# A change to a kernel

A Trainium2 kernel in raw Bass. Each change is traced through the code before it is run; then its result is given, and at the end why.

## The inputs

The reference program's inputs, by name, type and shape:

~~~text
L0_attn_x: float32 [4, 256, 256]
L0_attn_Wq: float32 [256, 2048]
L0_attn_bq: float32 [2048]
L0_attn_Wk: float32 [256, 2048]
L0_attn_bk: float32 [2048]
L0_attn_Wv: float32 [256, 2048]
L0_attn_bv: float32 [2048]
L0_attn_Wo: float32 [2048, 256]
L0_attn_bo: float32 [256]
L0_ffn_gate_w: float32 [8, 256]
L0_ffn_shared_wg: float32 [352, 256]
L0_ffn_shared_wu: float32 [352, 256]
L0_ffn_shared_wd: float32 [256, 352]
L0_ffn_exp_wg: float32 [8, 176, 256]
L0_ffn_exp_wu: float32 [8, 176, 256]
L0_ffn_exp_wd: float32 [8, 256, 176]
L1_attn_qkv_w: float32 [3072, 256]
L1_attn_qkv_b: float32 [3072]
L1_attn_out_w: float32 [256, 2048]
L1_attn_out_b: float32 [256]
L1_attn_sinks: float32 [32]
L1_ffn_gate_w: float32 [16, 256]
L1_ffn_gate_b: float32 [16]
L1_ffn_w1: float32 [16, 176, 256]
L1_ffn_b1: float32 [16, 176]
L1_ffn_w2: float32 [16, 256, 176]
L1_ffn_b2: float32 [16, 256]
L1_ffn_w3: float32 [16, 176, 256]
L1_ffn_b3: float32 [16, 176]
L1_ffn_ws1: float32 [352, 256]
L1_ffn_bs1: float32 [352]
L1_ffn_ws2: float32 [256, 352]
L1_ffn_bs2: float32 [256]
L1_ffn_ws3: float32 [352, 256]
L1_ffn_bs3: float32 [352]
~~~

## The kernel

This version passes the check below. Parts that the changes do not touch are left out, as marked.

~~~python
import math
from contextlib import ExitStack
import concourse.bass as bass
import numpy as np
from concourse import mybir
F32 = mybir.dt.float32
F32R = mybir.dt.float32r
BF16 = mybir.dt.bfloat16
ALU = mybir.AluOpType
ACT = mybir.ActivationFunctionType
AX = mybir.AxisListType
P = 128
B, T, D = 4, 256, 256
TOK = B * T
NT = TOK // P
KD = D // P
HALF = TOK // 2
H0, DH0 = 16, 128
G1, M1, DH1 = 8, 4, 64
WINDOW = 128
FF = 176
E = (8, 16)
TOPK = (2, 6)
NJ = tuple(-(-(e + 2) * FF // P) for e in E)
ROUTE_SCALE0 = 2.5
EPS = 1e-5
SCALE0 = 1.0 / math.sqrt(DH0)
MASKED = -1e30
PAD = -1e30
CHOSEN = 1e30
WQ, WKV, WOC, WFF, WQKV = 512, 1024, 1024, 896, 768
SEL, DOWN = 2 * D, 2 * D + P
QKV1 = (M1 + 2) * DH1
QK1 = (M1 + 1) * DH1
UNITS = 8
# ... lines 36 to 38 left out
AT_OUT = (AT_KV0 + N_KV0, AT_KV0 + N_KV0 + N_OUT + NJ[0] + N_QKV1)
AT_FF = (AT_OUT[0] + N_OUT, AT_OUT[1] + N_OUT)
AT_QKV1 = AT_FF[0] + NJ[0]
LOGITS = (4, 0)
assert all(n % 2 == 0 for n in (AT_KV0, *AT_OUT, *AT_FF, AT_QKV1))
def program(nc, x, wq0, wkv0, bq0, bk0, bv0, wo, bo, wff, b1, b3, b2, gates, gate_b,
            wqkv1, bqkv1, sinks, rope_cos, rope_sin, out):
    with ExitStack() as ctx:
        def sb(name, shape, dt=F32):
            return ctx.enter_context(nc.sbuf_tensor(name, shape, dt))
        sems = {}
        def sem(name):
            if name not in sems:
                sems[name] = ctx.enter_context(nc.semaphore(name))
            return sems[name]
        xres = sb("xres", [P, NT, D])
        xt_hi = sb("xt_hi", [P, KD, TOK], F32R)
        xt_lo = sb("xt_lo", [P, KD, TOK], F32R)
# ... lines 57 to 85 left out
        rstd = sb("rstd", [P, NT])
        lg = sb("lg", [P, NT, E[1]])
        val = sb("val", [P, NT, E[1] + 8])
        rep = sb("rep", [P, NT, E[1] + 8])
        top8 = sb("top8", [P, NT, 8])
        red = sb("red", [P, 4, NT])
        prob = sb("prob", [P, NT, E[1]])
        cw = sb("cw", [P, NT, E[1]])
        cw_s = sb("cw_s", [P, NT, P], F32R)
        negmax = sb("negmax", [P, 2, 2, 2])
        rsum = sb("rsum", [P, 2, 2, 2])
        rinv = sb("rinv", [P, 2, 2, 2])
        sink_d = sb("sink_d", [P, 2, 2, 2])
        sink_e = sb("sink_e", [P, 2, 2, 2])
        den = sb("den", [P, 2, 2, 2])
        vp = sb("vp", [P, NT, 3 * DH1])
        def group(**tiles):
            with ExitStack() as some:
                return [some.enter_context(nc.sbuf_tensor(n, shape, dt)) for n, (shape, dt) in tiles.items()]
        kt0, v0, qs, prb1, pt1 = group(
            kt0=([P, 2, TOK], F32), v0=([P, NT, 2 * DH0], F32), qs=([P, 2, T], F32),
            prb1=([P, 2, 1, 3 * P], F32), pt1=([P, 2, 1, 3 * P], F32))
        prb2, pt2, kt1, qt1, qkb, ra, rb, qks = group(
            prb2=([P, 2, 2, 3 * P], F32), pt2=([P, 2, 2, 3 * P], F32), kt1=([P, 2, 2, T], F32R),
            qt1=([P, 2, M1, T], F32R), qkb=([P, 2, QK1], F32), ra=([P, 2, QK1], F32), rb=([P, 2, QK1], F32),
            qks=([P, 2, M1 + 2, P], F32R))
        with nc.sbuf_tensor("xn", [P, NT, D], F32) as xn, nc.sbuf_tensor("lg_t", [P, TOK], F32) as lg_t, \
                nc.sbuf_tensor("s_t", [P, KD, TOK], F32) as s_t:
            _, o_sp = group(behind=([P, 8 * P], F32), o_sp=([P, 2, 2, TOK], F32R))
            o_hi = [o_sp[:, 1 - slot, 0, :] for slot in (0, 1)]
            o_lo = [o_sp[:, 1 - slot, 1, :] for slot in (0, 1)]
            sg, hf, hw, h_hi, h_lo = group(
                sg=([P, 2, HALF], F32), hf=([P, 2, HALF], F32), hw=([P, 2, HALF], F32),
                h_hi=([P, 2, HALF], F32R), h_lo=([P, 2, HALF], F32R))
        prb, pt = {1: prb1, 2: prb2}, {1: pt1, 2: pt2}
        ps = ctx.enter_context(nc.psum_tensor("ps", [P, 8, 512], F32))
        s_x, s_out = sem("x_in"), sem("out_written")
        s_first, s_small = sem("first_small_in"), sem("small_in")
        w_in = [sem("w_in0"), sem("w_in1")]
        w_half, w_split, w_used = sem("w_half"), sem("w_split"), sem("w_used")
        w_rest = sem("w_rest")
        NFIRST, NSMALL = 4, 14
        def wait_apart(eng, semaphore, value):
            eng.wait_ge(semaphore, value)
            eng.sem_inc(sem("waits_apart"), 1)
        def load_chunk(sp, src, n_static, n, slot, width):
            if n_static is None or n_static >= 2:
                sp.wait_ge(w_split, n - 1)
            sp.dma_start(raw[:, slot, 0:width], src).then_inc(w_in[slot], 16)
        def split_chunk(pool, n_static, n, pair, slot, width, hi_only=0):
            pool.wait_ge(w_in[slot], pair * 16 + 16)
            if n_static is None or n_static >= 2:
                wait_apart(pool, w_used, n - 1)
            nc.gpsimd.tensor_copy(w_hi[:, slot, 0:width], raw[:, slot, 0:width]).then_inc(w_half, 1)
            pool.wait_ge(w_half, n + 1)
            nc.gpsimd.tensor_tensor(w_lo[:, slot, 0:width - hi_only], raw[:, slot, 0:width - hi_only],
                                    w_hi[:, slot, 0:width - hi_only].bitcast(F32), ALU.subtract).then_inc(w_split, 1)
        def mm3(dst, l_hi, l_lo, r_hi, r_lo, start, stop):
            nc.tensor.matmul(dst, l_hi, r_hi, start=start, stop=False)
            nc.tensor.matmul(dst, l_hi, r_lo, start=False, stop=False)
            return nc.tensor.matmul(dst, l_lo, r_hi, start=False, stop=stop)
        def proj(dst, slot, col, width, stride, half):
            for k in range(KD):
                c = col + k * stride
                last = mm3(dst, w_hi[:, slot, c:c + width], w_lo[:, slot, c:c + width],
                           xt_hi[:, k, half * HALF:(half + 1) * HALF],
                           xt_lo[:, k, half * HALF:(half + 1) * HALF], k == 0, k == KD - 1)
            return last
        def proj_tok(dst, slot, col, width, t):
            for k in range(KD):
                c = col + k * width
                last = mm3(dst, xt_hi[:, k, t * P:(t + 1) * P], xt_lo[:, k, t * P:(t + 1) * P],
                           w_hi[:, slot, c:c + width], w_lo[:, slot, c:c + width], k == 0, k == KD - 1)
            return last
        def score_columns(parts, qt):
            at = qt * (P if parts == 1 else T)
            return slice(at, at + (qt + 1) * P)
        def groups(eng, body):
            body(0, 0, first=True)
            with eng.Fori(0, N_KV0 // 2 - 1) as i:
                body(i * 2 + 1, 1)
                body(i * 2 + 2, 0)
            body(N_KV0 - 1, 1, last=True)
        block = ctx.enter_context(nc.Block())
        @block.sync
        def _(sp):
            x_tiles = x.rearrange("(t p) d -> p t d", p=P)
            sp.dma_start(xres[:, 0:4, :], x_tiles[:, 0:4, :]).then_inc(s_x, 16)
            load_chunk(sp, wq0[0], 0, 0, 0, WQ)
            sp.wait_ge(s_x, 16)
            sp.dma_start(xres[:, 4:8, :], x_tiles[:, 4:8, :]).then_inc(s_x, 16)
            for dst, src in ((bq_c[:], bq0), (gate_f[:, 0, :], gates[0]), (gate_f[:, 1, :], gates[1]), (b2_f[:], b2)):
                sp.dma_start(dst, src).then_inc(s_first, 16)
            load_chunk(sp, wq0[1], 1, 1, 1, WQ)
            for dst, src in ((bk_c[:], bk0), (bv_c[:], bv0), (bo_c[:], bo),
                             (b1_c[0][:], b1[0]), (b1_c[1][:], b1[1]), (b3_c[0][:], b3[0]), (b3_c[1][:], b3[1]),
                             (gate_b_c[:], gate_b.to_broadcast([P, E[1]])),
                             (bqkv_c[:], bqkv1.to_broadcast([P, G1 * QKV1])),
                             (sinks_c[:], sinks.to_broadcast([P, G1 * M1])),
                             (cos_c[:, 0, :], rope_cos[0]), (cos_c[:, 1, :], rope_cos[1]),
                             (sin_c[:, 0, :], rope_sin[0]), (sin_c[:, 1, :], rope_sin[1])):
                sp.dma_start(dst, src).then_inc(s_small, 16)
            def stream(src, at, first, pairs, width, odd=0):
                with sp.Fori(first, pairs) as i:
                    for slot in (0, 1):
                        load_chunk(sp, src[bass.ds(i * 2 + slot, 1)].rearrange("a p n -> (a p) n"),
                                   None, i * 2 + (at + slot), slot, width)
                if odd:
                    load_chunk(sp, src[2 * pairs], None, at + 2 * pairs, 0, width)
            stream(wq0, AT_Q0, 1, N_Q0 // 2, WQ)
            stream(wkv0, AT_KV0, 0, N_KV0 // 2, WKV)
            stream(wo[0], AT_OUT[0], 0, N_OUT // 2, WOC)
            stream(wff[0], AT_FF[0], 0, NJ[0] // 2, WFF)
            stream(wqkv1, AT_QKV1, 0, N_QKV1 // 2, WQKV)
            stream(wo[1], AT_OUT[1], 0, 1, WOC)
            sp.wait_ge(w_rest, 2)
            stream(wo[1], AT_OUT[1], 1, N_OUT // 2, WOC)
            stream(wff[1], AT_FF[1], 0, NJ[1] // 2, WFF, odd=NJ[1] % 2)
            for n in range(4):
                sp.wait_ge(sem("res1"), n + 1)
                sp.dma_start(out.rearrange("(t p) d -> p t d", p=P)[:, 2 * n:2 * n + 2, :],
                             xres[:, 2 * n:2 * n + 2, :]).then_inc(s_out, 16)
            sp.wait_ge(s_out, 64)
        @block.gpsimd
        def _(pool):
            nc.gpsimd.memset(ident[:], 0.0).then_inc(sem("ident"), 1)
            nc.gpsimd.memset(eps_c[:], EPS).then_inc(sem("eps"), 1)
            pool.wait_ge(sem("ident"), 1)
            nc.gpsimd.affine_select(out=ident[:], in_=ident[:], compare_op=ALU.not_equal, fill=1.0,
                                    base=0, pattern=[[-1, P]], channel_multiplier=1).then_inc(sem("ident"), 1)
            split_chunk(pool, 0, 0, 0, 0, WQ)
            pool.wait_ge(s_first, 16 * NFIRST)
            nc.gpsimd.tensor_scalar(bq_s[:], bq_c[:], SCALE0, None, ALU.mult).then_inc(sem("bq_s"), 1)
            nc.gpsimd.tensor_copy(gate_hi[:], gate_f[:]).then_inc(sem("gates"), 1)
            pool.wait_ge(sem("gates"), 1)
            nc.gpsimd.tensor_tensor(gate_lo[:], gate_f[:], gate_hi[:].bitcast(F32), ALU.subtract).then_inc(sem("gates"), 1)
            split_chunk(pool, 1, 1, 0, 1, WQ)
            nc.gpsimd.memset(masks[:], 0.0).then_inc(sem("masks"), 1)
            pool.wait_ge(sem("masks"), 1)
# ... lines 225 to 234 left out
            with pool.Fori(1, N_Q0 // 2) as i:
                for slot in (0, 1):
                    split_chunk(pool, None, i * 2 + slot, i, slot, WQ)
            def split_high(n, pair, slot, width):
                pool.wait_ge(w_in[slot], pair * 16 + 16)
                wait_apart(pool, w_used, n - 1)
                nc.gpsimd.tensor_copy(w_hi[:, slot, 0:width], raw[:, slot, 0:width]).then_inc(w_half, 1)
            def split_low(n, slot, width):
                pool.wait_ge(w_half, n + 1)
                nc.gpsimd.tensor_tensor(w_lo[:, slot, 0:width], raw[:, slot, 0:width],
                                        w_hi[:, slot, 0:width].bitcast(F32), ALU.subtract).then_inc(w_split, 1)
            pool.wait_ge(s_small, 16 * NSMALL)
            pool.wait_ge(w_in[0], AT_KV0 // 2 * 16 + 16)
            pool.wait_ge(w_used, AT_KV0 - 1)
            for part, half, done, n in ((slice(0, 2 * D), sem("first_half"), sem("first_keys"), 1),
                                        (slice(2 * D, WKV), w_half, w_split, AT_KV0 + 1)):
                nc.gpsimd.tensor_copy(w_hi[:, 0, part], raw[:, 0, part]).then_inc(half, 1)
                pool.wait_ge(half, n)
# ... lines 253 to 257 left out
            def heads0(g, par, first=False, last=False):
                for v in range(UNITS):
                    b, hh = v // 2, v % 2
                    if not (first and v < 2):
                        wait_apart(pool, sem("scores1"), g * 8 + (v - 1))
                    nc.gpsimd.tensor_copy(qs[:, v % 2, :], qo[:, bass.ds(g * 2 * T + (b * H0 * T + hh * T), T)])\
                        .then_inc(sem("q_slot"), 1)
                    half = g // 2 if isinstance(g, int) else pool_i[0]
                    if v == 2:
                        split_high(g + (AT_KV0 + 1), half + AT_KV0 // 2 + (1 if par else 0), 1 - par, WKV)
                    if v == 3:
                        split_low(g + (AT_KV0 + 1), 1 - par, WKV)
            pool_i = [None]
            def groups_pool(body):
                body(0, 0, first=True)
                with pool.Fori(0, N_KV0 // 2 - 1) as i:
                    pool_i[0] = i
                    body(i * 2 + 1, 1)
                    pool_i[0] = i + 1
                    body(i * 2 + 2, 0)
                body(N_KV0 - 1, 1, last=True)
            groups_pool(heads0)
            def split_out(l):
                split_chunk(pool, None, AT_OUT[l] + 1, AT_OUT[l] // 2, 1, WOC)
                with pool.Fori(1, N_OUT // 2) as i:
                    for slot in (0, 1):
                        split_chunk(pool, None, i * 2 + (AT_OUT[l] + slot), i + AT_OUT[l] // 2, slot, WOC)
# ... lines 285 to 317 left out
            def rope(g, t):
                N = g * 8 + t
# ... lines 320 to 335 left out
            def heads1(g, par, first=False, last=False):
                for v in range(UNITS):
                    if not (last and v >= 5):
                        rope(g if v < 5 else g + 1, (v + 3) % 8)
                    n, slot = g + (AT_QKV1 + 1), 1 - par
                    part = slice(v % 2 * WQKV // 2, (v % 2 + 1) * WQKV // 2)
                    if v == 0:
                        half = g // 2 if isinstance(g, int) else pool_i[0]
# ... lines 344 to 363 left out
        def _(pe):
            def transpose_norm(l, half):
                for t in range(half * 4, half * 4 + 4):
                    pe.wait_ge(sem(f"xn{l}"), t + 1)
                    for k in range(KD):
                        last = nc.tensor.transpose(ps[:, k + 2 * (t // 4), (t % 4) * P:(t % 4 + 1) * P],
                                                   xn[:, t, k * P:(k + 1) * P], ident[:])
                    if t % 4 == 3:
                        last.then_inc(sem(f"xn_t{l}"), 1)
            def logits(l, half):
                for k in range(KD):
                    g = slice(k * P, (k + 1) * P)
                    r = slice(half * HALF, (half + 1) * HALF)
                    last = mm3(ps[:, LOGITS[l] + half, :], gate_hi[:, l, g], gate_lo[:, l, g],
                               xt_hi[:, k, r], xt_lo[:, k, r], k == 0, k == KD - 1)
                last.then_inc(sem(f"lg{l}"), 1)
            def logits_back(l):
                for half in (0, 1):
                    pe.wait_ge(sem(f"lg_t{l}"), half + 1)
                    for t in range(4):
                        last = nc.tensor.transpose(ps[:, LOGITS[l] + 2 + half, t * P:(t + 1) * P],
                                                   lg_t[:, (half * 4 + t) * P:(half * 4 + t + 1) * P], ident[:])
                    last.then_inc(sem(f"lg_tok{l}"), 1)
            def transposes_of(u, U, parts, bank):
                pe.wait_ge(sem(f"normed{parts}"), U + 1)
                for hh in range(parts):
                    for c in range(3):
                        last = nc.tensor.transpose(ps[:, bank + hh, c * P:(c + 1) * P],
                                                   prb[parts][:, u % 2, hh, c * P:(c + 1) * P], ident[:])
                last.then_inc(sem(f"p_t{parts}"), 1)
            def out_row(l, i, slot, r):
# ... lines 395 to 399 left out
                for m in range(KD):
                    c = r * D + m * P
                    for half in (0, 1):
                        h = slice(half * HALF, (half + 1) * HALF)
                        last = mm3(ps[:, m + 2 * half, :], w_hi[:, slot, c:c + P], w_lo[:, slot, c:c + P],
                                   o_hi[r % 2][:, h], o_lo[r % 2][:, h], False, False)
                last.then_inc(sem(f"o_used{l}") if r < 3 else w_used, 1)
            def out_first(l):
                pe.wait_ge(sem(f"exp{l + 1}"), N_KV0 * UNITS)
                for bank in range(4):
                    if l == 0 and bank == 2:
                        pe.wait_ge(sem("pt1"), N_KV0 * UNITS)
                    nc.tensor.matmul(ps[:, bank, :], zeros_b[:, 0:P], zeros_b[:], start=True, stop=False)
                out_row(l, 0, 0, 0)
# ... lines 414 to 430 left out
                def up(j, slot, half, st, first=False):
                    if half == 0:
                        pe.wait_ge(sem(f"up_split{l}"), j + 1)
                    proj(ps[:, 4 if half == 0 else 7, :], slot, 0, P, P, half).then_inc(sem(f"g{l}"), 1)
                    if not first:
                        pe.wait_ge(sem(f"gu{l}"), st)
                    proj(ps[:, 5, :], slot, 2 * P, P, P, half).then_inc(sem(f"u{l}"), 1)
                    if not first:
                        pe.wait_ge(sem(f"gw{l}"), st)
                    nc.tensor.matmul(ps[:, 6, :], w_hi[:, slot, SEL:DOWN], cw_t[:, half * HALF:(half + 1) * HALF],
                                     start=True, stop=True).then_inc(sem(f"wr{l}"), 1)
                def down(j, slot, half, st, stop=False):
                    if half == 0:
                        pe.wait_ge(w_split, j + (AT_FF[l] + 1))
                    pe.wait_ge(sem(f"h_lo{l}"), st + 1)
                    for m in range(KD):
                        c = DOWN + m * P
                        last = mm3(ps[:, m + 2 * half, :], w_hi[:, slot, c:c + P], w_lo[:, slot, c:c + P],
                                   h_hi[:, half, :], h_lo[:, half, :], False, stop)
                    last.then_inc(w_used if half else sem(f"h_used{l}"), 1)
# ... lines 451 to 454 left out
                pe.wait_ge(sem("b2"), 2)
                pe.wait_ge(sem(f"s_t{l}"), 4)
                for half in (0, 1):
                    for m in range(KD):
                        if l == 1:
                            nc.tensor.matmul(ps[:, m + 2 * half, :], b2_st[:, m * P:(m + 1) * P],
                                             cw_t[:, half * HALF:(half + 1) * HALF], start=True, stop=False)
                        else:
                            nc.tensor.matmul(ps[:, m + 2 * half, :], zeros_b[:, 0:P], zeros_b[:], start=True, stop=False)
                def four(i):
                    for k in (1, 2, 3, 4):
                        st = i * 4 + k
                        jj = k // 2
                        up(i * 2 + jj, jj % 2, k % 2, st)
                        down(i * 2 + (k - 1) // 2, ((k - 1) // 2) % 2, (k - 1) % 2, st - 1)
                with pe.Fori(0, loops) as i:
                    four(i)
                for st in range(4 * loops + 1, steps):
                    up(st // 2, (st // 2) % 2, st % 2, st)
                    down((st - 1) // 2, ((st - 1) // 2) % 2, (st - 1) % 2, st - 1, stop=st - 1 >= steps - 2)
                down(NJ[l] - 1, ((steps - 1) // 2) % 2, 1, steps - 1, stop=True)
            def gate_and_back(l):
                for half in (0, 1):
                    if (l, half) == (0, 1):
                        pe.wait_ge(sem("prod_second"), KD)
                    else:
                        pe.wait_ge(sem(f"prod{l}"), 2 * half + 2)
                    for t in range(4):
                        for m in range(KD):
                            c = (half * 4 + t) * P
                            last = nc.tensor.transpose(ps[:, 4 + half * 2 + t // 2, (t % 2) * D + m * P:(t % 2) * D + (m + 1) * P],
                                                       s_t[:, m, c:c + P], ident[:])
                        if t % 2:
                            last.then_inc(sem(f"prod_t{l}"), 1)
            pe.wait_ge(sem("ident"), 2)
            transpose_norm(0, 0)
            transpose_norm(0, 1)
            def queries(i, first):
                for slot in (0, 1):
                    pe.wait_ge(w_split, i * 2 + (slot + 1))
                    for cc in (0, 1):
                        for half in (0, 1):
                            if first and slot == 0 and cc == 0:
                                pe.wait_ge(sem("xt0"), 2 * half + 2)
                            if not (first and slot == 0):
                                pe.wait_ge(sem("q0_evac_act" if half == 0 else "q0_evac_dve"), i * 4 + (slot * 2 + cc - 1))
                            last = proj(ps[:, cc * 2 + half, :], slot, cc * 2 * P, P, P, half)
                            last.then_inc(w_used if (cc, half) == (1, 1) else sem(f"q0_ps{half}"), 1)
                        if first and (slot, cc) == (0, 0):
                            pe.wait_ge(sem("gates"), 2)
                            logits(0, 0)
                            logits(0, 1)
                        if first and (slot, cc) == (0, 1):
                            logits_back(0)
            queries(0, True)
            with pe.Fori(1, N_Q0 // 2) as i:
                queries(i, False)
            def keys0(g, par, hh, half, n, first=False):
                if not first:
                    pe.wait_ge(sem("k0"), g * 4 + n)
                proj(ps[:, 6, :], par, hh * KD * P, P, P, half).then_inc(sem("k0_ps"), 1)
            def values0(g, par, n, first=False):
                if not first:
                    pe.wait_ge(sem("v0"), g * 4 + n)
                proj_tok(ps[:, 7, 0:T], par, 4 * P, T, 2 * n)
                proj_tok(ps[:, 7, T:2 * T], par, 4 * P, T, 2 * n + 1).then_inc(sem("v0_ps") if n < 3 else w_used, 1)
            def scores0(g, v, first):
                b, hh = v // 2, v % 2
                pe.wait_ge(sem("q_slot"), g * 8 + (v + 1))
                if v in (0, 1, 4, 5):
                    pe.wait_ge(sem("k0"), g * 4 + (1 + hh + v // 4 * 2))
                if not (first and v < 2):
                    pe.wait_ge(sem("exp1"), g * 8 + (v - 1))
                bank = v % 2
                nc.tensor.matmul(ps[:, bank, 0:P], qs[:, bank, 0:P], kt0[:, hh, b * T:b * T + P], start=True, stop=True)
                nc.tensor.matmul(ps[:, bank, P:3 * P], qs[:, bank, P:T], kt0[:, hh, b * T:b * T + T], start=True, stop=True)\
                    .then_inc(sem("scores1"), 1)
            def heads_out0(g, v, first):
                b, hh = v % 8 // 2, v % 2
                pe.wait_ge(sem("pt1"), g * 8 + (v + 1))
                if not (first and v < 2):
                    pe.wait_ge(sem("o_evac1"), g * 8 + (v - 1))
                if hh == 0:
                    pe.wait_ge(sem("v0"), g * 4 + (v // 2 + 1))
                bank = 4 + v % 2
                nc.tensor.matmul(ps[:, bank, 0:T], v0[:, 2 * b, hh * P:(hh + 1) * P], pt1[:, v % 2, 0, 0:T],
                                 start=True, stop=False)
                nc.tensor.matmul(ps[:, bank, P:T], v0[:, 2 * b + 1, hh * P:(hh + 1) * P], pt1[:, v % 2, 0, T:3 * P],
                                 start=False, stop=True).then_inc(sem("o_ps1"), 1)
            def transposed0(g, v, first):
                if not (first and v < 2):
                    pe.wait_ge(sem("pt1"), g * 8 + (v - 1))
                transposes_of(v, g * 8 + v, 1, 2 + v % 2)
# ... lines 548 to 583 left out
            def projected1(g, par, t, first=False):
                if not first:
                    pe.wait_ge(sem("qkv1"), g * 8 + t)
                proj_tok(ps[:, 7, 0:QKV1], par, 0, QKV1, t).then_inc(sem("qkv1_ps") if t < NT - 1 else w_used, 1)
            def transposed_qk(g, t):
                pe.wait_ge(sem("qk_lo"), g * 8 + (t + 1))
                for c in range(M1 + 2):
                    last = nc.tensor.transpose(ps[:, 4 + c // 4, (c % 4) * P:(c % 4 + 1) * P].bitcast(F32R),
                                               qks[:, t % 2, c, :], ident_r[:])
                last.then_inc(sem("qk_t"), 1)
            def scores1(g, v, first):
# ... lines 595 to 599 left out
                for hh in (0, 1):
                    bank = (v % 2) * 2 + hh
                    for qt in (0, 1):
                        at = slice(qt * T, qt * T + T)
                        q = qt1[:, b % 2, 2 * pr + hh, qt * P:(qt + 1) * P]
                        nc.tensor.matmul(ps[:, bank, at], q, kt1[:, b % 2, 0, :], start=True, stop=False)
                        last = nc.tensor.matmul(ps[:, bank, at], q, kt1[:, b % 2, 1, :], start=False, stop=True)
                last.then_inc(sem("scores2"), 1)
            def transposed1(g, v, first, tiles):
                if not (first and v < 1):
                    pe.wait_ge(sem("pt2"), g * 8 + v)
                pe.wait_ge(sem("qk_out"), g * 8 + tiles)
                transposes_of(v, g * 8 + v, 2, 4)
            def heads_out1(g, v, first):
                b = v % 8 // 2
                pe.wait_ge(sem("pt2"), g * 8 + (v + 1))
                if not (first and v < 1):
                    pe.wait_ge(sem("o_evac2"), g * 8 + v)
                for hh in (0, 1):
                    c = slice(DH1 * (1 - hh), DH1 * (1 - hh) + P)
                    nc.tensor.matmul(ps[:, 6, 0:T], vp[:, 2 * b, c], pt2[:, v % 2, hh, 0:T], start=hh == 0, stop=False)
                    last = nc.tensor.matmul(ps[:, 6, P:T], vp[:, 2 * b + 1, c], pt2[:, v % 2, hh, T:3 * P],
                                            start=False, stop=hh == 1)
                last.then_inc(sem("o_ps2"), 1)
# ... lines 624 to 671 left out
        def _(act):
            def load_table(func):
                nc.scalar.activation(warm[:, 1:2], warm[:, 0:1], func)
            def norm(l):
                for half in (0, 1):
                    act.wait_ge(sem(f"mv{l}"), 4 * half + 4)
                    t = slice(4 * half, 4 * half + 4)
                    nc.scalar.activation(std[:, t], mv[:, t, 1], ACT.Sqrt, bias=eps_c[:], scale=1.0).then_inc(sem(f"std{l}"), 1)
                    act.wait_ge(sem(f"xn_t{l}"), half + 1)
                    for k in range(KD):
                        nc.scalar.activation(xt_hi[:, k, half * HALF:(half + 1) * HALF], ps[:, k + 2 * half, :], ACT.Copy)\
                            .then_inc(sem(f"xt_hi{l}"), 1)
            def logits_out(l, half):
                act.wait_ge(sem(f"lg{l}"), half + 1)
                nc.scalar.activation(lg_t[:, half * HALF:(half + 1) * HALF], ps[:, LOGITS[l] + half, :], ACT.Copy)\
                    .then_inc(sem(f"lg_t{l}"), 1)
            def token_logits(l, dst, func, done):
                act.wait_ge(sem(f"lg_tok{l}"), 2)
                for half in (0, 1):
                    nc.scalar.activation(dst[:, half * 4:half * 4 + 4, 0:E[l]],
                                         ps[:, LOGITS[l] + 2 + half, :].rearrange("p (t c) -> p t c", c=P)[:, :, 0:E[l]],
                                         func).then_inc(done, 1)
            def exps(g, u, parts, first, hh=0):
# ... lines 695 to 699 left out
                for qt in (0, 1):
                    c = slice(0, P) if qt == 0 else slice(P, 3 * P)
                    last = nc.scalar.activation(prb[parts][:, u % 2, hh, c], ps[:, bank, score_columns(parts, qt)], ACT.Exp,
                                                bias=negmax[:, u % 2, qt, hh:hh + 1], scale=-1.0,
# ... lines 704 to 708 left out
            def evac_transposed(g, u, parts, bank, first):
                act.wait_ge(sem(f"p_t{parts}"), g * 8 + (u + 1))
                if not (first and u < 2):
                    act.wait_ge(sem(f"o_ps{parts}"), g * 8 + (u - 1))
                nc.scalar.activation(pt[parts][:, u % 2, 0:parts, :], ps[:, bank:bank + parts, 0:3 * P], ACT.Copy)\
                    .then_inc(sem(f"pt{parts}"), 1)
# ... lines 715 to 744 left out
                def silu(j, half, st):
                    if not (isinstance(st, int) and st < 2):
                        act.wait_ge(sem(f"gu{l}"), st - 1)
                    wait_apart(act, sem(f"g{l}"), st + 1)
                    nc.scalar.activation(sg[:, half, :], ps[:, 4 if half == 0 else 7, :], ACT.Silu,
                                         bias=b1_c[l][:, bass.ds(j, 1)], scale=1.0).then_inc(sem(f"silu{l}"), 1)
                def high(j, half, st):
                    act.wait_ge(sem(f"gw{l}"), st + 1)
                    if not (isinstance(st, int) and st < 2):
                        if half:
                            act.wait_ge(w_used, j + AT_FF[l])
                        else:
                            act.wait_ge(sem(f"h_used{l}"), j)
                    nc.scalar.activation(h_hi[:, half, :], hw[:, half, :], ACT.Copy).then_inc(sem(f"h_hi{l}"), 1)
                def four(i, first):
                    for k in range(4):
                        st = k if first else i * 4 + k
                        j = (0 if first else i * 2) + k // 2
                        silu(j, k % 2, st)
                        high(j, k % 2, st)
# ... lines 765 to 781 left out
            def heads(l, i, r):
                if l == 0:
                    return qo[:].rearrange("p (b h t) -> p b h t", b=B, t=T)[:, :, bass.ds(i * 8 + r, 1), :]\
                        .rearrange("p b h t -> p b (h t)")
                return qo[:].rearrange("p (g n) -> p g n", n=TOK)[:, bass.ds(i * 8 + r, 1), :]\
                    .rearrange("p g (b t) -> p (g b) t", b=B)
# ... lines 788 to 793 left out
            def queries(i):
                for c in range(4):
                    act.wait_ge(sem("q0_ps0"), i * 4 + (c + 1))
                    nc.scalar.activation(q_view[:, 0:HALF, bass.ds(i * 4 + c, 1)].rearrange("p t c -> p (t c)"), ps[:, (c % 2) * 2, :],
                                         ACT.Identity, bias=bq_s[:, bass.ds(i * 4 + c, 1)], scale=SCALE0)\
                        .then_inc(sem("q0_evac_act"), 1)
                    if isinstance(i, int) and c == 0:
                        logits_out(0, 0)
                        logits_out(0, 1)
                    if isinstance(i, int) and c == 1:
                        token_logits(0, prob, ACT.Sigmoid, sem("prob0"))
# ... lines 805 to 810 left out
            def keys0(g, hh, half, n):
                wait_apart(act, sem("k0_ps"), g * 4 + (n + 1))
                nc.scalar.activation(kt0[:, hh, half * HALF:(half + 1) * HALF], ps[:, 6, :], ACT.Identity,
                                     bias=bk_c[:, bass.ds((g + n // 4) * 2 + hh, 1)], scale=1.0).then_inc(sem("k0"), 1)
            keys0(0, 0, 0, 0)
            keys0(0, 1, 0, 1)
            def heads0(g, par, first=False, last=False):
                for v in range(UNITS):
                    if not (first and v < 2):
                        evac_transposed(g, v - 2, 1, 2 + v % 2, first)
                    exps(g, v, 1, first)
                    if v in (1, 3):
                        keys0(g, v // 2, 1, 2 + v // 2)
                    if v in (5, 6) and not last:
                        keys0(g, v - 5, 0, 4 + v - 5)
                    if v in (1, 3) and last:
                        high(0, 0, v // 2)
# ... lines 828 to 832 left out
            def qk_high(g, t):
                N = g * 8 + t
                act.wait_ge(sem("rotated"), N + 1)
                if not (isinstance(g, int) and g == 0 and t < 2):
                    act.wait_ge(sem("qk_t"), N - 1)
                nc.scalar.activation(qks[:, t % 2, 0:M1 + 1, 0:DH1], ra[:, t % 2, :].rearrange("p (h d) -> p h d", d=DH1),
                                     ACT.Copy)
                nc.scalar.activation(qks[:, t % 2, M1 + 1, DH1:P], ra[:, t % 2, M1 * DH1:QK1], ACT.Copy)\
                    .then_inc(sem("qk_hi"), 1)
            def qk_out(g, t):
                act.wait_ge(sem("qk_t"), g * 8 + (t + 1))
                at = slice(t % 2 * P, (t % 2 + 1) * P)
                nc.scalar.activation(qt1[:, t // 2 % 2, :, at], ps[:, 4, :].rearrange("p (h t) -> p h t", h=M1), ACT.Copy)
                nc.scalar.activation(kt1[:, t // 2 % 2, :, at], ps[:, 5, 0:2 * P].rearrange("p (h t) -> p h t", h=2),
                                     ACT.Copy).then_inc(sem("qk_out"), 1)
# ... lines 848 to 852 left out
            logits_out(1, 1)
            qk_high(0, 2)
            qk_out(0, 1)
            token_logits(1, lg, ACT.Copy, sem("lg"))
            load_table(ACT.Exp)
            def heads1(g, par, first=False, last=False):
                for v in range(UNITS):
                    if not (first and v < 2):
                        evac_transposed(g, v - 2, 2, 4, first)
                    if not (last and v >= 6):
                        qk_out(g if v < 6 else g + 1, (v + 2) % 8)
                    exps(g, v, 2, first, 0)
                    if not (last and v >= 5):
                        qk_high(g if v < 5 else g + 1, (v + 3) % 8)
                    exps(g, v, 2, first, 1)
                    if last and v == 4:
                        act.wait_ge(sem("shifted"), 1)
                        nc.scalar.activation(prob[:], lg[:], ACT.Exp).then_inc(sem("prob1"), 1)
                    if last and v >= 6:
                        act.wait_ge(sem("qk_t"), N_QKV1 * NT)
                        high(1, 0, v - 6)
            groups(act, heads1)
            for v in (6, 7):
                evac_transposed(N_QKV1 - 1, v, 2, 4, False)
            out_projection(1, 2)
            experts(1)
        @block.vector
        def _(dve):
            def heads(l, i, r):
                if l == 0:
                    return qo[:].rearrange("p (b h t) -> p b h t", b=B, t=T)[:, :, bass.ds(i * 8 + r, 1), :]\
                        .rearrange("p b h t -> p b (h t)")
                return qo[:].rearrange("p (g n) -> p g n", n=TOK)[:, bass.ds(i * 8 + r, 1), :]\
                    .rearrange("p g (b t) -> p (g b) t", b=B)
            def norm_stats(l, half):
                for t in range(half * 4, half * 4 + 4):
                    if l == 1 and t % 2 == 0:
                        dve.wait_ge(sem("res0"), t // 2 + 1)
                    nc.vector.bn_stats(stats[:, t, :], xres[:, t, :]).then_inc(sem(f"stats{l}"), 1)
                for t in range(half * 4, half * 4 + 4):
                    dve.wait_ge(sem(f"stats{l}"), t + 1)
                    nc.vector.bn_aggr(mv[:, t, :], stats[:, t, :]).then_inc(sem(f"mv{l}"), 1)
            def norm_apply(l, half):
                h = slice(half * 4, half * 4 + 4)
                dve.wait_ge(sem(f"std{l}"), half + 1)
                nc.vector.reciprocal(rstd[:, h], std[:, h]).then_inc(sem(f"rstd{l}"), 1)
                dve.wait_ge(sem(f"rstd{l}"), half + 1)
                for t in range(half * 4, half * 4 + 4):
                    nc.vector.tensor_scalar(xn[:, t, :], xres[:, t, :], mv[:, t, 0:1], rstd[:, t:t + 1],
                                            ALU.subtract, ALU.mult).then_inc(sem(f"xn{l}"), 1)
            def norm_low(l, half):
                for k in range(KD):
                    h = slice(half * HALF, (half + 1) * HALF)
                    dve.wait_ge(sem(f"xt_hi{l}"), 2 * half + k + 1)
                    nc.vector.tensor_tensor(xt_lo[:, k, h], ps[:, k + 2 * half, :], xt_hi[:, k, h].bitcast(F32),
                                            ALU.subtract).then_inc(sem(f"xt{l}"), 1)
            routed = {0: 0, 1: 0}
            def step(l, ins):
                routed[l] += 1
                ins.then_inc(sem(f"route{l}"), 1)
            def settle(l):
                dve.wait_ge(sem(f"route{l}"), routed[l])
            def shift_logits():
                dve.wait_ge(sem("lg"), 2)
                step(1, nc.vector.tensor_reduce(red[:, 0, :], lg[:], AX.X, ALU.max))
                settle(1)
                nc.vector.tensor_tensor(lg[:], lg[:], red[:, 0, :].unsqueeze(2).to_broadcast([P, NT, E[1]]),
                                        ALU.subtract).then_inc(sem("shifted"), 1)
            def scores_of(l):
                e = E[l]
                sc = prob[:, :, 0:e]
                step(l, nc.vector.memset(val[:, :, e:e + 8], PAD))
                if l == 1:
# ... lines 926 to 936 left out
            def choose(l):
                e = E[l]
                settle(l)
                for t in range(NT):
                    step(l, nc.vector.max(top8[:, t, :], val[:, t, 0:e + 8]))
                settle(l)
                step(l, nc.vector.memset(top8[:, :, TOPK[l]:8], PAD))
                settle(l)
                for t in range(NT):
                    step(l, nc.vector.match_replace(rep[:, t, 0:e + 8], top8[:, t, :], val[:, t, 0:e + 8], CHOSEN))
# ... lines 947 to 977 left out
            def maxima(g, u, parts, first):
                U = g * 8 + u
# ... lines 980 to 994 left out
            def normalised(g, u, parts):
                U = g * 8 + u
# ... lines 997 to 1004 left out
                for hh in range(parts):
                    for qt in (0, 1):
                        c = slice(0, P) if qt == 0 else slice(P, 3 * P)
                        last = nc.vector.tensor_scalar(prb[parts][:, u % 2, hh, c], prb[parts][:, u % 2, hh, c],
                                                       rinv[:, u % 2, qt, hh:hh + 1], None, ALU.mult)
                last.then_inc(sem(f"normed{parts}"), 1)
            def low(l, i, r):
                dve.wait_ge(sem(f"o_hi{l}"), i * 8 + (r + 1))
                nc.vector.tensor_tensor(o_lo[r % 2].rearrange("p (b t) -> p b t", b=B), heads(l, i, r),
                                        o_hi[r % 2].bitcast(F32).rearrange("p (b t) -> p b t", b=B), ALU.subtract)\
                    .then_inc(sem(f"o_split{l}"), 1)
            def out_projection(l, ahead):
                for i in range(N_OUT // 2):
                    for r in range(8):
                        if i or r >= ahead:
                            low(l, i, r)
                        if (l, i, r) == (1, 0, 2):
                            scores_of(1)
                        if (l, i, r) == (1, 0, 4):
                            choose(1)
                        if (l, i, r) == (1, 1, 0):
                            weigh(1)
            def experts(l):
                def step(j, half, st):
                    first = isinstance(st, int) and st < 2
                    dve.wait_ge(sem(f"silu{l}"), st + 1)
                    dve.wait_ge(sem(f"u{l}"), st + 1)
                    nc.vector.scalar_tensor_tensor(hf[:, half, :], ps[:, 5, :], b3_c[l][:, bass.ds(j, 1)], sg[:, half, :],
                                                   ALU.add, ALU.mult).then_inc(sem(f"gu{l}"), 1)
                    dve.wait_ge(sem(f"gu{l}"), st + 1)
                    dve.wait_ge(sem(f"wr{l}"), st + 1)
                    if not first:
                        dve.wait_ge(sem(f"h_hi{l}"), st - 1)
                    nc.vector.tensor_tensor(hw[:, half, :], ps[:, 6, :], hf[:, half, :], ALU.mult).then_inc(sem(f"gw{l}"), 1)
                    dve.wait_ge(sem(f"h_hi{l}"), st + 1)
                    nc.vector.tensor_tensor(h_lo[:, half, :], hw[:, half, :], h_hi[:, half, :].bitcast(F32), ALU.subtract)\
                        .then_inc(sem(f"h_lo{l}"), 1)
                def four(i, first):
                    for k in range(4):
                        step((0 if first else i * 2) + k // 2, k % 2, k if first else i * 4 + k)
                four(0, True)
                steps = 2 * NJ[l]
                with dve.Fori(1, steps // 4) as i:
                    four(i, False)
                for st in range(steps // 4 * 4, steps):
                    step(st // 2, st % 2, st)
                for half in (0, 1) if l == 1 else (0,):
                    for m in range(KD):
                        dve.wait_ge(sem(f"gate{l}"), 2 * half + m + 1)
                        h = slice(half * HALF, (half + 1) * HALF)
                        nc.vector.tensor_tensor(s_t[:, m, h], s_t[:, m, h],
                                                xn[:, half * 4 + m * 2:half * 4 + m * 2 + 2, :].rearrange("p a b -> p (a b)"),
                                                ALU.mult).then_inc(sem(f"prod{l}"), 1)
                for n in range(4):
                    dve.wait_ge(sem(f"prod_t{l}"), n + 1)
                    xv = xres[:, 2 * n:2 * n + 2, :].rearrange("p a b -> p (a b)")
                    nc.vector.tensor_tensor(xv, xv, ps[:, 4 + n, :], ALU.add).then_inc(sem(f"res{l}"), 1)
                    if l == 0 and n == 1:
                        norm_stats(1, 0)
                        norm_apply(1, 0)
            dve.wait_ge(s_x, 16)
            norm_stats(0, 0)
            norm_apply(0, 0)
            dve.wait_ge(s_x, 32)
            norm_stats(0, 1)
            norm_low(0, 0)
            norm_apply(0, 1)
            norm_low(0, 1)
            q_view = qo[:].rearrange("p (t c) -> p t c", c=H0)
            def queries(i):
                for c in range(4):
                    if c % 2:
                        dve.wait_ge(w_used, i * 2 + (AT_Q0 + c // 2 + 1))
                    else:
                        dve.wait_ge(sem("q0_ps1"), i * 2 + (c // 2 + 1))
                    nc.vector.tensor_scalar(q_view[:, HALF:TOK, bass.ds(i * 4 + c, 1)].rearrange("p t c -> p (t c)"),
                                            ps[:, (c % 2) * 2 + 1, :], bq_c[:, bass.ds(i * 4 + c, 1)], SCALE0, ALU.add,
                                            ALU.mult)\
                        .then_inc(sem("q0_evac_dve"), 1)
                    if isinstance(i, int) and c:
                        (scores_of, choose, weigh)[c - 1](0)
            dve.wait_ge(s_first, 16 * NFIRST)
            queries(0)
            with dve.Fori(1, N_Q0 // 2) as i:
                queries(i)
            dve.wait_ge(s_small, 16 * NSMALL)
            def values0(g, n):
                if n < 3:
                    dve.wait_ge(sem("v0_ps"), g * 3 + (n + 1))
                else:
                    dve.wait_ge(w_used, g + (AT_KV0 + 1))
                nc.vector.tensor_copy(v0[:, 2 * n:2 * n + 2, :].rearrange("p a b -> p (a b)"), ps[:, 7, :]).then_inc(sem("v0"), 1)
            def results0(g, v):
                b, hh = v % 8 // 2, v % 2
                g_of, U = (g - 1 if v < 0 else g), g * 8 + v
                dve.wait_ge(sem("o_ps1"), U + 1)
                nc.vector.tensor_scalar(qo[:, bass.ds(g_of * 2 * T + (b * H0 * T + hh * T), T)], ps[:, 4 + v % 2, 0:T],
                                        bv_c[:, bass.ds(g_of * 2 + hh, 1)], None, ALU.add).then_inc(sem("o_evac1"), 1)
            values0(0, 0)
            dve.wait_ge(sem("masks"), 4)
# ... lines 1105 to 1129 left out
            def tile1(g, t):
                N = g * 8 + t
                if t < NT - 1:
                    dve.wait_ge(sem("qkv1_ps"), g * 7 + (t + 1))
                else:
                    dve.wait_ge(w_used, g + (AT_QKV1 + 1))
                if not (isinstance(g, int) and g == 0 and t < 2):
                    dve.wait_ge(sem("rotated"), N - 1)
                bias = bqkv_c[:, bass.ds(g * QKV1, QKV1)]
                nc.vector.tensor_tensor(qkb[:, t % 2, :], ps[:, 7, 0:QK1], bias[:, 0:QK1], ALU.add).then_inc(sem("qkb"), 1)
                nc.vector.tensor_tensor(vp[:, t, DH1:2 * DH1], ps[:, 7, QK1:QKV1], bias[:, QK1:QKV1], ALU.add)\
                    .then_inc(sem("qkv1"), 1)
            def qk_low(g, t):
                dve.wait_ge(sem("qk_hi"), g * 8 + (t + 1))
                rotated = ra[:, t % 2, :]
                nc.vector.tensor_tensor(qks[:, t % 2, 0:M1 + 1, DH1:P], rotated.rearrange("p (h d) -> p h d", d=DH1),
                                        qks[:, t % 2, 0:M1 + 1, 0:DH1].bitcast(F32), ALU.subtract)
                nc.vector.tensor_tensor(qks[:, t % 2, M1 + 1, 0:DH1], rotated[:, M1 * DH1:QK1],
                                        qks[:, t % 2, M1 + 1, DH1:P].bitcast(F32), ALU.subtract).then_inc(sem("qk_lo"), 1)
            def results1(g, v):
                b, pr = v % 8 // 2, v % 2
                g_of, U = (g - 1 if v < 0 else g), g * 8 + v
                dve.wait_ge(sem("o_ps2"), U + 1)
                nc.vector.tensor_copy(qo[:, bass.ds(g_of * 2 * TOK + (pr * TOK + b * T), T)], ps[:, 6, 0:T])\
                    .then_inc(sem("o_evac2"), 1)
# ... lines 1155 to 1203 left out
def selection(l):
    sel = np.zeros((NJ[l] * P, P), np.float32)
    for f in range((E[l] + 2) * FF):
        e = min(f // FF, E[l])
        sel[f, e] = sel[f, 32 + e] = 1.0
    return sel.reshape(NJ[l], P, P).transpose(0, 2, 1)
def rows(parts, l):
    width = parts[0].shape[-1]
    parts = [a.reshape(-1, width) for a in parts]
    have = sum(a.shape[0] for a in parts)
    return np.concatenate(parts + [np.zeros((NJ[l] * P - have, width), np.float32)], 0)
def pack_experts(l, gate, up, down):
    g, u, d = (rows(a, l) for a in (gate, up, down))
    def stationary(a):
        return a.reshape(NJ[l], P, KD, P).transpose(0, 3, 2, 1).reshape(NJ[l], P, KD * P)
    return np.concatenate([stationary(g), stationary(u), selection(l), d.reshape(NJ[l], P, D)], 2)
def columns(v, l):
    return rows([a.reshape(-1, 1) for a in v], l).reshape(NJ[l], P).T
def kernel(**inputs):
# ... lines 1223 to 1226 left out
    def by_pairs(w):
        return w.reshape(KD, P, 8, 2, P).transpose(2, 1, 3, 0, 4).reshape(8, P, 4 * P)
    def out_rows(w):
        return w.reshape(4, 4, P, D).transpose(0, 2, 1, 3).reshape(4, P, 4 * D)
# ... lines 1231 to 1246 left out
    arrays = {
        "x": f("L0_attn_x").reshape(TOK, D),
        "wq0": by_pairs(f("L0_attn_Wq")),
        "wkv0": np.concatenate([by_pairs(f("L0_attn_Wk")), wv], 2),
        "bq0": f("L0_attn_bq").reshape(H0, P).T, "bk0": f("L0_attn_bk").reshape(H0, P).T,
# ... lines 1252 to 1269 left out
    for name, v in arrays.items():
        v = np.ascontiguousarray(v)
        host[f"in_{name}"] = v
        ap[name] = nc.dram_tensor(f"in_{name}", v.shape, mybir.dt.from_np(v.dtype), kind="ExternalInput").ap()
    out = nc.dram_tensor("out", (TOK, D), F32, kind="ExternalOutput").ap()
    program(nc, ap["x"], ap["wq0"], ap["wkv0"], ap["bq0"], ap["bk0"], ap["bv0"], (ap["wo_0"], ap["wo_1"]), ap["bo"],
            (ap["wff_0"], ap["wff_1"]), (ap["b1_0"], ap["b1_1"]), (ap["b3_0"], ap["b3_1"]), ap["b2"], ap["gates"],
            ap["gate_b"], ap["wqkv1"], ap["bqkv1"], ap["sinks"], ap["rope_cos"], ap["rope_sin"], out)
# ... lines 1278 to 1280 left out
~~~

## The check

Each version is built for the chip and then run in the instruction-level simulator with its race detector on. The run must end, and the outputs must be finite and agree with the reference within bounds. A version can fail by a data race, a semaphore race, a deadlock, NaN or inf, wrong values, a read of memory that it has not written, or a refusal by the build. The simulator fills memory that was never written with NaN and refuses most reads of bytes that still belong to an earlier tile.

## Change 1, to the kernel above

~~~diff
--- before.py
+++ after.py
@@ -170,9 +170,10 @@
         @block.sync
         def _(sp):
             x_tiles = x.rearrange("(t p) d -> p t d", p=P)
-            sp.dma_start(xres[:, 0:4, :], x_tiles[:, 0:4, :]).then_inc(s_x, 16)
+            for t in (0, 2):
+                sp.dma_start(xres[:, t:t + 2, :], x_tiles[:, t:t + 2, :]).then_inc(s_x, 16)
+            sp.wait_ge(s_x, 32)
             load_chunk(sp, wq0[0], 0, 0, 0, WQ)
-            sp.wait_ge(s_x, 16)
             sp.dma_start(xres[:, 4:8, :], x_tiles[:, 4:8, :]).then_inc(s_x, 16)
             for dst, src in ((bq_c[:], bq0), (gate_f[:, 0, :], gates[0]), (gate_f[:, 1, :], gates[1]), (b2_f[:], b2)):
                 sp.dma_start(dst, src).then_inc(s_first, 16)
@@ -488,13 +489,14 @@
                             last.then_inc(sem(f"prod_t{l}"), 1)
             pe.wait_ge(sem("ident"), 2)
             transpose_norm(0, 0)
-            transpose_norm(0, 1)
             def queries(i, first):
                 for slot in (0, 1):
                     pe.wait_ge(w_split, i * 2 + (slot + 1))
                     for cc in (0, 1):
                         for half in (0, 1):
                             if first and slot == 0 and cc == 0:
+                                if half:
+                                    transpose_norm(0, 1)
                                 pe.wait_ge(sem("xt0"), 2 * half + 2)
                             if not (first and slot == 0):
                                 pe.wait_ge(sem("q0_evac_act" if half == 0 else "q0_evac_dve"), i * 4 + (slot * 2 + cc - 1))
@@ -886,6 +888,8 @@
                     .rearrange("p g (b t) -> p (g b) t", b=B)
             def norm_stats(l, half):
                 for t in range(half * 4, half * 4 + 4):
+                    if l == 0 and t in (0, 2, 4):
+                        dve.wait_ge(s_x, 16 * (t // 2 + 1))
                     if l == 1 and t % 2 == 0:
                         dve.wait_ge(sem("res0"), t // 2 + 1)
                     nc.vector.bn_stats(stats[:, t, :], xres[:, t, :]).then_inc(sem(f"stats{l}"), 1)
@@ -1062,10 +1066,8 @@
                     if l == 0 and n == 1:
                         norm_stats(1, 0)
                         norm_apply(1, 0)
-            dve.wait_ge(s_x, 16)
             norm_stats(0, 0)
             norm_apply(0, 0)
-            dve.wait_ge(s_x, 32)
             norm_stats(0, 1)
             norm_low(0, 0)
             norm_apply(0, 1)
~~~

### Trace

1. The hunks, in order.
   - Sync, first hunk: one load of `xres[:, 0:4, :]` becomes two loads, tiles 0:2 and 2:4, each adding 16 to `s_x`. The wait moves ahead of `load_chunk(sp, wq0[0], ...)` and rises from 16 to 32. The load of tiles 4:8 follows.
   - Tensor engine: `transpose_norm(0, 1)` (banks 2 and 3, `xn0`, `xn_t0`) moves into `queries(0, True)`, between the half 0 and half 1 projections of slot 0, cc 0.
   - Vector, `norm_stats`: for l == 0, waits on `s_x` of 16, 32 and 48 at t = 0, 2, 4.
   - Vector, main line: `dve.wait_ge(s_x, 16)` and `dve.wait_ge(s_x, 32)` go.

2. Total of `s_x`. Three loads add 16 each, so it ends at 48. Formulas: t = 0 gives 16·1, t = 2 gives 16·2, t = 4 gives 16·3. Tiles 5 to 7 follow the wait at t = 4 on the same queue. The printed `s_x` waits on the vector engine were the two removed ones, and each tile is still preceded by a wait. Does any value exceed what is produced? No: 48 is reached once the third load lands.

3. Does the moved sync wait stop the stream? `sp.wait_ge(s_x, 32)` needs only the two loads before it, which wait on nothing. Then `wq0[0]` loads with `w_in[0]`, unchanged, and tiles 4:8 are issued. That third load cannot add to `s_x` before 32, so the vector waits for 32 and for 48 each have one meaning: all of the first two loads, then all three.

4. Which increments can meet the wait for 16? The sync queue issues
   `sp.dma_start(xres[:, t:t + 2, :], x_tiles[:, t:t + 2, :]).then_inc(s_x, 16)`
   for t = 0 and t = 2 with no wait between them. The vector engine then runs `dve.wait_ge(s_x, 16)` and reads `xres[:, 0, :]` and `xres[:, 1, :]`. The outer dimension is 128 partitions on both sides, so each load spreads over 16 engines, each posting +1. The Trainium skill's page on DMA states that completion is not FIFO per issuing engine, and that with two DMAs in flight on one semaphore the wait can pass before the first has fully landed, because the second's early increments fill the count. Example: 12 engines finish load 0, four of those also finish their share of load 2; `s_x` is 16 while four engines' partitions of tiles 0 and 1 are still unwritten. `bn_stats(stats[:, 0, :], xres[:, 0, :])` may then read them. Does another wait close this on the vector queue? Before t = 0 only the `s_x` wait stands there. The sync engine's wait for 32 orders its own later loads, not the vector engine. The question stays open as a fault.

5. Was the former code of the same kind? It issued 0:4, waited for 16 on sync, and only then issued 4:8 on `s_x`, so 16 could come from one load alone. `s_first` and `s_small` take several loads each, but printed waits ask for the full totals, 16·4 and 16·14; `s_out` asks for 64. Those are unambiguous.

6. Can the moved transposes deadlock? The tensor queue does `transpose_norm(0, 0)`, waits `w_split` 1, `xt0` 2, projects half 0, then waits `xn0` 5 to 8. The vector order is stats half 0, apply, stats half 1, `norm_low(0, 0)`, `norm_apply(0, 1)`, `norm_low(0, 1)`. `xt0` 2 needs `xt_hi0` 2, from the scalar engine after `xn_t0` 1. `xn0` 5 needs `std0` 2, from `mv0` 8. None needs the half 0 projection. `xt0` 4 then follows `xn_t0` 2, incremented in the moved call before its wait. The chain is acyclic.

7. Banks. The half 0 projection writes `ps[:, 0, :]`; its last readers are the scalar copy and `norm_low(0, 0)`, and `pe.wait_ge(sem("xt0"), 2)` covers both, since each low part waits for its copy. Moved transposes write banks 2 and 3, which the half 0 projection does not touch. The half 1 projection writes bank 1, freed by the same count 2. Banks 2 and 3 are next written at cc = 1, after `xt0` 4. This closes, and the projection's operands in half 0 of `xt_hi` and `xt_lo` are ready at `xt0` 2.

8. Ranking. Transposes, banks and later counts hold. The certain structural fault is the vector wait for 16, which increments of two unordered loads can meet; an early read of `xres` is its possible consequence, not on every schedule. The forecast is a rejection for a semaphore race at the first `norm_stats` wait.

Verdict before the run: it fails with a semaphore race (chance of passing: 6 in 100).

### Result

The version failed with a semaphore race.

~~~text
SemaphoreRace: DVE (I-5965) waits for semaphore $100 x_in >= 16, which can be met by SP (I-52) (incremented it to 16) and also by SP (I-53) (incremented it to 32): on hardware the wait may pass after either.
~~~

## Trying a fix

Step 4 found this fault. DVE (I-5965) is the t = 0 wait of `norm_stats`, `x_in` >= 16; SP (I-52) and SP (I-53) are the loads of tiles 0:2 and 2:4. A separate semaphore for the second load keeps both waits exact without serialising the loads.

~~~diff
--- before.py
+++ after.py
@@ -171,7 +171,8 @@
         def _(sp):
             x_tiles = x.rearrange("(t p) d -> p t d", p=P)
-            for t in (0, 2):
-                sp.dma_start(xres[:, t:t + 2, :], x_tiles[:, t:t + 2, :]).then_inc(s_x, 16)
-            sp.wait_ge(s_x, 32)
+            for t, done in ((0, s_x), (2, sem("x_mid"))):
+                sp.dma_start(xres[:, t:t + 2, :], x_tiles[:, t:t + 2, :]).then_inc(done, 16)
+            sp.wait_ge(s_x, 16)
+            sp.wait_ge(sem("x_mid"), 16)
             load_chunk(sp, wq0[0], 0, 0, 0, WQ)
             sp.dma_start(xres[:, 4:8, :], x_tiles[:, 4:8, :]).then_inc(s_x, 16)
@@ -890,5 +891,5 @@
                 for t in range(half * 4, half * 4 + 4):
                     if l == 0 and t in (0, 2, 4):
-                        dve.wait_ge(s_x, 16 * (t // 2 + 1))
+                        dve.wait_ge(sem("x_mid") if t == 2 else s_x, 32 if t == 4 else 16)
                     if l == 1 and t % 2 == 0:
                         dve.wait_ge(sem("res0"), t // 2 + 1)
~~~

Only the load of tiles 0:2 can now meet `s_x` >= 16: the load of tiles 4:8 is issued after sync has waited for that count, and raises it to 32. Tiles 2:4 have one increment and one value, 16. One more semaphore is allocated, and a left-out line could depend on something moved. The tensor engine's moved transposes traced as acyclic and free of bank conflicts, so a pass is likely. Chance of passing: 91 in 100.

The patched version passed the check.

The pass confirms that the wait for 16 was the fault, and the patch cures it; the patched version was not run on a chip. The two loads may still overlap, each wait on tiles 0:4 has one source, and the moved transposes stay. The sync waits before `wq0[0]` and the load of tiles 4:8 keep the order that the change had. No other printed wait needs the same mending: those on `s_first`, `s_small` and `s_out` ask for full totals.

## Why change 1 failed

Two loads in flight on one semaphore make a count below their total ambiguous: it does not say which load landed. The rule comes from the message and from the Trainium skill's DMA page. Before the change, the sync queue waited for 16 before it issued the second load on `s_x`, and that wait protected the vector wait. A chip could be harmed: `bn_stats` could read stale partitions of `xres` (not run).

The trace in hindsight. The forecast was right. Step 4 decided it, with a valid mixture: 12 increments from the first load plus 4 from the second make 16. Step 3 holds for 32 and 48, because the third load is issued only after 32; the wait for 16 was rightly left to step 4. The result settles step 4's open question. The patched version keeps the moved transposes and passed, which agrees with steps 6 and 7. The scalar engine's call of `norm(0)`, on which those two steps rest, is in left-out lines; only its definition is printed.

To carry over. When one DMA is split into several on the same semaphore, check every wait below the total: each increment that the wait does not count must be ordered after the wait, or after the increments that it counts.
